# A change to a kernel

A Trainium2 kernel in Tile. Each change is traced through the code before it is run; then its result is given, and at the end why.

## The inputs

The reference program's inputs, by name, type and shape:

~~~text
x: float32 [4, 256, 256]
ctx_512: float32 [4, 64, 64]
g_xattn: float32 [4]
g_ffn: float32 [4]
L0_xattn_Wq: float32 [2048, 256]
L0_xattn_w_kc_q: float32 [16, 128, 192]
L0_xattn_w_kc_kv: float32 [16, 128, 64]
L0_xattn_W_qr: float32 [16, 192, 64]
L0_xattn_W_kr: float32 [16, 64, 64]
L0_xattn_Wo: float32 [256, 2048]
L0_ffn_gate_w: float32 [16, 256]
L0_ffn_gate_b: float32 [16]
L0_ffn_w1: float32 [16, 176, 256]
L0_ffn_b1: float32 [16, 176]
L0_ffn_w2: float32 [16, 256, 176]
L0_ffn_b2: float32 [16, 256]
L0_ffn_w3: float32 [16, 176, 256]
L0_ffn_b3: float32 [16, 176]
L0_ffn_ws1: float32 [352, 256]
L0_ffn_bs1: float32 [352]
L0_ffn_ws2: float32 [256, 352]
L0_ffn_bs2: float32 [256]
L0_ffn_ws3: float32 [352, 256]
L0_ffn_bs3: float32 [352]
L1_xattn_Wq: float32 [2048, 256]
L1_xattn_w_kc_q: float32 [16, 128, 192]
L1_xattn_w_kc_kv: float32 [16, 128, 64]
L1_xattn_W_qr: float32 [16, 192, 64]
L1_xattn_W_kr: float32 [16, 64, 64]
L1_xattn_Wo: float32 [256, 2048]
L1_ffn_w1: float32 [1024, 256]
L1_ffn_b1: float32 [1024]
L1_ffn_w2: float32 [256, 1024]
L1_ffn_b2: float32 [256]
L2_xattn_Wq: float32 [256, 256]
L2_xattn_Wkv_expand: float32 [512, 64]
L2_xattn_Wout: float32 [256, 256]
L2_ffn_weight: float32 [256, 256]
L2_ffn_bias: float32 [256]
L3_xattn_Wq: float32 [256, 256]
L3_xattn_Wkv_expand: float32 [512, 64]
L3_xattn_Wout: float32 [256, 256]
L3_ffn_gate_w: float32 [256, 8]
L3_ffn_w_gate_up: float32 [8, 256, 1024]
L3_ffn_w_down: float32 [8, 512, 256]
L3_ffn_shared_gate_up: float32 [256, 1024]
L3_ffn_shared_down: float32 [512, 256]
~~~

## The kernel

This version passes the check below. Parts that the changes do not touch are left out, as marked.

~~~python
# ... lines 1 to 5 stand in the diff
from concourse import mybir
from concourse.masks import make_identity
from concourse._compat import with_exitstack
F32 = mybir.dt.float32
BF16 = mybir.dt.bfloat16
F16 = mybir.dt.float16
I32 = mybir.dt.int32
U32 = mybir.dt.uint32
AF = mybir.ActivationFunctionType
ALU = mybir.AluOpType
AX = mybir.AxisListType
P = 128
B, S, D = 4, 256, 256
T = B * S
NT = T // P
TH = 512
NG = T // TH
TPG = TH // P
L, DC = 64, 64
NH, DK, CQ, CQH, R = 16, 128, 192, 96, 64
NP = NH // 2
NQ = NH // 4
# ... lines 28 to 31 left out
ROUND = 12582912.0
# ... lines 33 to 38 left out
def _blocks(experts, keep):
    return (T * keep + experts * (P - 1)) // P
# ... lines 41 to 57 left out
def tile_flamingo(ctx: ExitStack, tc: tile.TileContext, a: dict, out: bass.AP):
    nc = tc.nc
    const = ctx.enter_context(tc.tile_pool(name="const", bufs=1))
    sb = ctx.enter_context(tc.tile_pool(name="sb", bufs=2))
    dram = ctx.enter_context(tc.tile_pool(name="dram", bufs=1, space=bass.MemoryType.DRAM))
    psum = ctx.enter_context(tc.tile_pool(name="psum", bufs=2, space=bass.MemoryType.PSUM))
    def ps_mm():
        return psum.tile([P, 512], F32, tag="mm", name="mm", bufs=4)
    def ps_wide():
        return psum.tile([P, 2, 512], F32, tag="wide", name="wide", bufs=2)
    def t4(shape, name, dtype=F32):
        return sb.tile(shape, dtype, tag="t4", name=name, bufs=6)
    def region(tag, cols, name):
        return sb.tile([P, cols], F32, tag=tag, name=name, bufs=1)
    class Carver:
        def __init__(self, *regions):
            self.left = list(regions)
        def __call__(self, shape, dtype=F32):
            n = int(np.prod(shape[1:]))
            words = n if dtype in (F32, I32) else (n + 1) // 2
            i = next(i for i, r in enumerate(self.left) if r.shape[1] >= words)
# ... lines 79 to 87 left out
    def small(shape, name, bufs=3, dtype=F32):
        return sb.tile(shape, dtype, tag=name, name=name, bufs=bufs)
# ... lines 90 to 105 left out
    ident = const.tile([P, P], F32, tag="ident", name="ident")
    make_identity(nc, ident)
    ones = const.tile([P, P], F32, tag="ones", name="ones")
# ... lines 109 to 128 left out
    block = take(NB0)
# ... lines 130 to 137 left out
    before = take(P, left16)
# ... lines 139 to 141 left out
    ident16 = const.tile([P, P], BF16, tag="ident16", name="ident16")
# ... lines 143 to 163 left out
    def head_attention(layer, quant):
        def pieces(w):
            made = whole(a[f"L{layer}_q_out"])(w)
# ... lines 167 to 187 left out
    at = [0, 0]
# ... lines 189 to 191 left out
            w = sb.tile([P, 2048], F32, tag="C", name=f"w_{name}", bufs=C_SLOTS)
# ... lines 193 to 197 left out
    def forward(n):
        for _ in range(min(n, len(waiting))):
            waiting.pop(0)[1]()
    def ready(name):
        while any(name == of for of, _ in waiting):
# ... lines 203 to 210 left out
        for name, parts, at, n in (("w13", P, 0, W0U), ("w2", R2, W0U, 2 * D)):
# ... lines 212 to 215 left out
    def load_experts3(lo, hi, after=None):
# ... lines 217 to 250 left out
    def prepare():
# ... lines 252 to 267 left out
        ps = ps_mm()
# ... lines 269 to 272 left out
        ps = ps_mm()
# ... lines 274 to 297 left out
        yield
    sums0 = [dram.tile([T + P, D], F32, tag=f"sums0{i}", name=f"sums0{i}") for i in range(2)]
    sums3 = [dram.tile([T + P, D], F32, tag="sums3", name="sums3")]
    def zeroed(rows, zeros):
        nc.sync.dma_start(out=rows.rearrange("(p r) d -> p (r d)", p=P), in_=zeros[:, : rows.shape[0] * D // P])
    def tiled(rows, layer):
        order = "(p t) d -> p t d" if layer == 0 else "(t p) d -> p t d"
        return rows[:T].rearrange(order, t=NT)
# ... lines 306 to 308 left out
    def layernorm(g, scalar=False):
        mv = small([P, TPG, 2], "mv")
        for i in range(TPG):
            st = small([P, 6], "st")
            nc.vector.bn_stats(st, x[g * TPG + i])
            nc.vector.bn_aggr(mv[:, i, :], st)
        rstd = small([P, TPG], "rstd")
        nc.scalar.activation(rstd, mv[:, :, 1], AF.Sqrt, bias=eps)
        nc.vector.reciprocal(rstd, rstd)
        xn = []
        if scalar:
            shift = small([P, TPG], "shift")
            nc.vector.scalar_tensor_tensor(shift, mv[:, :, 0], -1.0, rstd, ALU.mult, ALU.mult)
        for i in range(TPG):
            n = sb.tile([P, D], F32, tag="xn", name="xn", bufs=6)
            if scalar:
                nc.scalar.activation(n, x[g * TPG + i], AF.Identity, bias=shift[:, i : i + 1], scale=rstd[:, i : i + 1])
                xn.append(n)
                continue
            kept["normal"] = nc.vector.tensor_scalar(
                n, x[g * TPG + i], mv[:, i, 0:1], rstd[:, i : i + 1], ALU.subtract, ALU.mult
            )
            xn.append(n)
        return xn
    def transposed(tiles, dtype=F32):
        xT = sb.tile([P, 2, TH], dtype, tag="xT", name="xT", bufs=2)
        for c in range(2):
            ps = ps_mm()
            for i, n in enumerate(tiles):
                nc.tensor.transpose(ps[:, i * P : (i + 1) * P], n[:, c * P : (c + 1) * P], ident)
            evacuate(xT[:, c, :], ps)
        return xT
    def normalised():
        out = []
        for g in range(NG):
            xn = layernorm(g)
            out.append((transposed(xn), xn))
        return out
    def mm2(ps, w, xT):
        for c in range(2):
            nc.tensor.matmul(ps, w(c), xT[:, c, :], start=(c == 0), stop=(c == 1))
    def exponentials(e, src):
        groups, n = e.shape[1], e.shape[2]
        mx = sb.tile([P, 16], F32, tag="mx", name="mx", bufs=3)[:, :groups]
        nc.vector.tensor_reduce(mx, src, AX.X, ALU.max)
        nc.vector.tensor_tensor(e, src, mx.unsqueeze(2).to_broadcast([P, groups, n]), ALU.subtract)
        nc.scalar.activation(e, e, AF.Exp)
    def weights(e):
        groups, n = e.shape[1], e.shape[2]
        sm = sb.tile([P, 16], F32, tag="sm", name="sm", bufs=3)[:, :groups]
        nc.vector.tensor_reduce(sm, e, AX.X, ALU.add)
        nc.vector.reciprocal(sm, sm)
        nc.gpsimd.tensor_tensor(e, e, sm.unsqueeze(2).to_broadcast([P, groups, n]), ALU.mult)
# ... lines 362 to 364 left out
    def transposed_pairs(e):
        aT = t4([P, NP, P], "attnT")
        ev = e.rearrange("p h l -> p (h l)")
        for half in range(2):
            ps = ps_mm()
            for i in range(4):
                pr = half * 4 + i
                nc.tensor.transpose(ps[:, i * P : (i + 1) * P], ev[:, pr * P : (pr + 1) * P], ident)
# ... lines 373 to 379 stand in the diff
            next(beside, None)
            if i < NT:
                made[i] = scores(i)
            if i >= 3:
                gated_add(i - 3, outs.pop(i - 3)[:, :D], gate)
            if 1 <= i <= NT:
# ... lines 386 to 391 stand in the diff
            made = first(i)
            if pending is not None:
                second(i - 1, pending)
            pending = made
        second(n - 1, pending)
    def fold_scores0():
        wqk = region("wqk", 2048, "wqk0")
        wide = wqk[:, :1024].rearrange("p (f i s d) -> p f i s d", f=NQ, i=2, s=2)
# ... lines 400 to 402 left out
        for f2 in range(NQ // 2):
            wides = [ps_mm() for _ in range(2)]
            rests = [ps_mm() for _ in range(2)]
# ... lines 406 to 445 left out
    def fold_queries0(f):
        w = loaded[f"L0_qk{f}"]
        w_q = w[:, :1024].rearrange("k (h d) -> k h d", h=4)
        w_kc = w[:, 1024:1792].rearrange("k (h q) -> k h q", h=4)
        for c in range(2):
            for up in range(2):
                ps = ps_mm()
# ... lines 453 to 462 left out
                nc.scalar.copy(
# ... lines 464 to 471 left out
    def fold_output(w_kv, parts):
# ... lines 473 to 475 left out
        for part in parts:
            w_o, n, done = part()
# ... lines 478 to 508 left out
    def latent_attend(qcT, wvo, gate, swapped=False, beside=iter(())):
# ... lines 510 to 551 left out
    def attention0(gate):
        xT = [transposed(layernorm(0))]
# ... lines 554 to 600 left out
        def rest_to_latent(f):
            sums[f, 1] = [ps_mm() for _ in range(2)]
            qrs = [made.pop(6 * f + 2 + g) for g in range(NG)]
            for s in range(2):
                for g in range(NG):
# ... lines 606 to 617 left out
        def finished(f, g):
            for up, ps in enumerate(sums.pop((f, g))):
                last.append(nc.scalar.copy(qcT[g][:, 2 * f + up, :], ps))
        wide = None
        later = prepare()
        last: list = []
        output = fold_output(w_kv0, [lambda: (w_o0, NH, lambda: None)])
        for n in range(6 * NQ + 2):
            f, m = divmod(n, 6)
            if n == 2:
                xT.append(transposed(layernorm(1)))
            if f < NQ:
# ... lines 630 to 632 left out
                if m % 3 == 1 and f >= NQ - 2:
                    next(output)
# ... lines 635 to 642 left out
            if n >= 6:
                next(later, None)
        tanh = nc.scalar.activation(tg, gates, AF.Tanh)
        tc.add_manual_dep(
            tanh.ins,
            last[-1].ins.name,
            mybir.DependencyInfo(mybir.DependencyClass.NoSync, mybir.DependencyReason.SCHED_ONLY),
            reason="its table is that of the exponentials",
# ... lines 651 to 653 left out
        s2 = kept["s2"] = sb.tile([P, 768], F32, tag="hits", name="s2", bufs=1)
# ... lines 655 to 658 left out
        latent_attend(qcT, wvo, gate, swapped=True)
        load_experts0(14, 16)
    def fold1():
        w_qr = ready("L1_qr")[:CQH].rearrange("q (s h r) -> q s h r", s=2, h=NH)
        inner = t4([P, NP, DK], "inner")
        for h8 in range(2):
            w_kcT = ready(f"L1_qk{h8}")[:CQH].rearrange("q (h s k) -> q h s k", h=NP, s=2)
            ps = ps_mm()
# ... lines 667 to 679 stand in the diff
        used("L1_qr")
        w_kr = ready("L1_kv")[:, NH * DC : NH * DC + NP * DC].rearrange("r (i d) -> r i d", i=NP)
        folded = t4([DK, NP, 2, DC], "folded")
        pss = [ps_mm() for _ in range(2)]
        for i in range(NP):
            for j, ps in enumerate(pss):
                rows = slice(j * R, (j + 1) * R)
                nc.tensor.matmul(
                    ps[:, i * DC : (i + 1) * DC], inner[rows, i, :], w_kr[rows, i, :], start=True, stop=True
                )
        for j, ps in enumerate(pss):
            evacuate(folded[:, :, j, :], ps.rearrange("k (i d) -> k i d", i=NP))
        folded = folded.rearrange("k i j d -> k (i j) d")
        yield
        weff = region("weff", 2048, "weff").rearrange("p (c n) -> p c n", c=2)
        for h8 in range(2):
            w_q = ready(f"L1_wq{h8}").rearrange("k (h d) -> k h d", h=NP)
            for c in range(2):
                ps = ps_mm()
# ... lines 699 to 704 left out
                        stop=True,
                    )
                evacuate(weff[:, c, h8 * 512 : (h8 + 1) * 512], ps)
                if c:
                    used(f"L1_wq{h8}")
                yield
        wvo = yield from fold_output(ready("L1_kv")[:, : NH * DC], streamed("L1_wo", 2048, NP))
        used("L1_kv")
# ... lines 713 to 719 stand in the diff
            yield
            xT = transposed(xn)
            for pr in range(NP):
                ps = ps_mm()
                mm2(ps, lambda c: weff[:, c, pr * P : (pr + 1) * P], xT)
                evacuate(qcT[g][:, pr, :], ps)
                if pr % 4 == 3:
                    yield
        for _ in queries(0):
            pass
        latent_attend(qcT, wvo, gate, beside=zip_longest(queries(1), ternary))
        for _ in ternary:
            pass
    def keys_values(layer, kbd, vbd):
        kept[layer] = kbd, vbd = (
# ... lines 735 to 737 left out
        w_kv = loaded[f"L{layer}"][:DC, 1024:1536]
        nc.gpsimd.memset(vbd, 0.0)
        yield
        for half in range(2):
            ps = ps_mm()
            kT = ps[:, : B * L].rearrange("p (b l) -> p b l", b=B)
            nc.tensor.matmul(kT, w_kv[:, half * P : (half + 1) * P], ctxT[:, :, 0, :], start=True, stop=True)
            if layer == 3:
                for i in range(4):
                    nc.scalar.mul(kbd[:, half, :, i, :], kT, which[:, i : i + 1])
                yield
                continue
            for b in range(B):
                nc.vector.tensor_tensor(
                    kbd[:, half, b],
                    kT[:, b : b + 1, :].to_broadcast([P, 4, L]),
                    which.unsqueeze(2).to_broadcast([P, 4, L]),
                    ALU.mult,
                )
        for b in range(B):
            ps = ps_mm()
# ... lines 759 to 762 left out
            for j in range(2):
                rows = slice(j * L, (j + 1) * L)
                if layer == 3:
                    nc.scalar.copy(vbd[rows, b, :, j, :], psv[rows, :, j, :])
                else:
                    evacuate(vbd[rows, b, :, j, :], psv[rows, :, j, :])
            yield
    def attention23(layer, gate, beside):
        kbd, vbd = kept.pop(layer)
        w = loaded[f"L{layer}"]
# ... lines 773 to 775 left out
        def queries(g):
            xn = layernorm(g, layer == 3)
            yield
            xT = transposed(xn)
            yield
            pss = [ps_mm() for _ in range(2)]
            for half, ps in enumerate(pss):
                mm2(ps, lambda c: w_q[:, c, half * P : (half + 1) * P], xT)
            for half, ps in enumerate(pss):
                nc.scalar.mul(xT[:, half, :], ps, 0.25)
            qT.append(xT)
        for _ in queries(0):
            pass
        def scores(t):
            g, i = divmod(t, TPG)
# ... lines 791 to 840 left out
            cT = sb.tile([P, 2 * P], F32, tag="xn", name="ctxTok", bufs=6)
# ... lines 842 to 865 left out
        for _ in beside:
            pass
    def chosen(xT, w, n, keep, bias, gate, cut):
# ... lines 869 to 908 left out
        yield
        return gated, mask
    def placed(mask, n, keep, nb, stride, number, cut, keeping):
        repeated = t4([P, 1024], "repeated")
        places16 = repeated[:, :512].bitcast(F16).rearrange("p (q t) -> p q t", t=NT)
        blocks16 = repeated[:, 512:].bitcast(F16)[:, : nb * NT].rearrange("p (b t) -> p b t", t=NT)
        number16 = cut([P, NT], F16)
        nc.gpsimd.tensor_copy(places16, place.unsqueeze(2).to_broadcast([P, P, NT]))
        nc.gpsimd.tensor_copy(blocks16, block16[:, :nb].unsqueeze(2).to_broadcast([P, nb, NT]))
        nc.gpsimd.tensor_copy(number16, number)
        order = [cut([P, NT, 8 + n]) for _ in range(2)]
# ... lines 920 to 925 left out
        ps = ps_mm()
        pos_ps = ps[:, : (NT + 1) * n].rearrange("p (t e) -> p t e", e=n)
        nc.tensor.matmul(pos_ps, before, m16, start=True, stop=False)
        for j in range(1, NT + 1):
            nc.tensor.matmul(pos_ps[:, j:, :], ones16, m16[:, : NT + 1 - j, :], start=False, stop=(j == NT))
        step, at = 1, 0
        while step < n:
            a_, b_ = order[at], order[1 - at]
            nc.vector.tensor_tensor(b_[:, :, 8:], a_[:, :, 8:], a_[:, :, 8 - step : 8 - step + n], ALU.add)
            step, at = 2 * step, 1 - at
        rank = cut([P, NT, n])
        nc.vector.tensor_tensor(rank, order[at][:, :, 8:], mask, ALU.mult)
        yield
# ... lines 939 to 945 left out
        nc.vector.tensor_tensor(
            per[:, :, :8],
            pos[:, NT, :].unsqueeze(2).to_broadcast([P, n, 8]),
            full.unsqueeze(1).to_broadcast([P, n, 8]),
            ALU.is_gt,
        )
        nc.vector.tensor_reduce(nblocks, per[:, :, :8], AX.X, ALU.add)
        nc.vector.tensor_tensor(
            per, nblocks.unsqueeze(1).to_broadcast([P, n, n]), upto[:, :n, :n], ALU.mult
        )
        nc.vector.tensor_reduce(ends, per, AX.X, ALU.add)
        nc.vector.tensor_tensor(first, ends, nblocks, ALU.subtract)
        place_of = cut([P, NT, n])
        nc.vector.scalar_tensor_tensor(
            place_of, first.unsqueeze(1).to_broadcast([P, NT, n]), float(P), pos[:, :NT, :], ALU.mult, ALU.add
        )
        yield
        dest = cut([P, keep * NT])
        rank2, place2 = (v.rearrange("p t e -> p (t e)") for v in (rank, place_of))
        for k in range(keep):
            nc.vector.scalar_tensor_tensor(own[:, k, :], rank2, float(k + 1), place2, ALU.is_equal, ALU.mult)
        nc.vector.tensor_reduce(dest, own.rearrange("p k (t e) -> p (k t) e", e=n), AX.X, ALU.add)
# ... lines 968 to 971 left out
        nc.vector.tensor_scalar(blk, dest, (1.0 - P) / 2, 1.0 / P, ALU.add, ALU.mult)
        nc.vector.tensor_scalar(blk, blk, ROUND, None, ALU.add)
        nc.vector.tensor_scalar(each, blk, ROUND, None, ALU.subtract)
        nc.vector.scalar_tensor_tensor(
            off16.rearrange("p k t -> p (k t)"), each, -float(P), dest, ALU.mult, ALU.add
        )
        yield
        hit = [cut([P, P, NT], F16) for _ in range(2)]
        val = [cut([P, nb, NT], F16) for _ in range(2)]
        ps = ps_mm()
        src = ps[:, :nb]
        for k in range(keep):
            h, v = hit[k % 2], val[k % 2]
            nc.vector.tensor_tensor(h, places16, off16[:, k : k + 1, :].to_broadcast([P, P, NT]), ALU.is_equal)
            nc.vector.tensor_tensor(v, blocks16, blk16[:, k : k + 1, :].to_broadcast([P, nb, NT]), ALU.is_equal)
            nc.vector.tensor_tensor(v, v, number16.unsqueeze(1).to_broadcast([P, nb, NT]), ALU.mult)
            for t in range(NT):
                nc.tensor.matmul(
                    src,
                    h[:, :, t],
                    v[:, :, t],
                    start=(k == 0 and t == 0),
                    stop=(k == keep - 1 and t == NT - 1),
                )
            yield
        none = cut([P, nb])
        scatter = keeping([P, nb], I32)
        gather = keeping([P, nb], I32)
        nc.vector.tensor_scalar(none, src, 0.0, spare, ALU.is_equal, ALU.mult)
        nc.vector.scalar_tensor_tensor(scatter, src, -1.0, none, ALU.add, ALU.add)
        listed = nc.vector.tensor_scalar(gather, scatter, T - 1, None, ALU.bitwise_and)
        passed = own.rearrange("p k m -> p (k m)").bitcast(F16)[:, : nb * n].rearrange("p (b e) -> p b e", e=n)
        expert = keeping([P, nb])
        offset = keeping([1, nb], I32)
        used_blocks = keeping([1, 1], I32)
        nc.vector.tensor_copy(used_blocks, ends[0:1, n - 1 : n])
        over = nc.vector.tensor_tensor(
            passed,
            block[:, :nb].unsqueeze(2).to_broadcast([P, nb, n]),
            ends.unsqueeze(1).to_broadcast([P, nb, n]),
            ALU.is_ge,
        )
# ... lines 1014 to 1020 stand in the diff
        for g, xn in enumerate(normal):
            for i, n in enumerate(xn):
                t = g * TPG + i
                nc.sync.dma_start(out=tiled(xd, layer)[:, t, :D], in_=n)
        return xd
    def with_weights(xd, layer, gated):
        nc.sync.dma_start(out=tiled(xd, layer)[:, :, D:], in_=gated)
    class Experts:
        def __init__(self, route, xd, n, nb, stride, width, chunk, sums, w, bias, hTs, between, rows, hot, room):
            self.gather, self.scatter, self.expert, self.offset, self.used = route
            self.xd, self.experts, self.nb, self.stride = xd, n, nb, stride
            self.width, self.chunk, self.n = width, chunk, width // chunk
            self.extra = 0 if bias is None else 1
            self.sums, self.w, self.bias, self.hTs = sums, w, bias, hTs
            self.between = between
            self.rows, self.hot, self.room = rows, hot, room
            self.held: list = []
            self.hits: dict = {}
            self.ring = [sb.tile([P, 4, D], F32, tag="xT", name="ring", bufs=2) for _ in range(2)]
            self.weight: dict = {}
            self.near: dict = {}
            self.xs: dict = {}
            self.at: dict = {}
            self.st: dict = {}
        def fetch(self, b):
            tag, bufs = ("xn", 6) if b < self.sure else ("low", 1)
            xs = sb.tile([P, 272 if b < self.sure else 512], F32, tag=tag, name="xs", bufs=bufs)[:, : D + self.experts]
            nc.gpsimd.indirect_dma_start(
                out=xs,
                out_offset=None,
                in_=self.xd,
                in_offset=bass.IndirectOffsetOnAxis(ap=self.gather[:, b : b + 1].bitcast(U32), axis=0),
            )
            self.xs[b] = xs
        def turn(self, b):
# ... lines 1056 to 1062 stand in the diff
                    n = min(8, self.sure - first)
                    if n > 0:
                        self.near[first // 8] = small([1, 8], "near", 2, I32)
                        behind(nc.vector.tensor_copy(self.near[first // 8][:, :n], self.offset[0:1, first : first + n]), copied)
            offset = self.near[b // 8][:, b % 8 : b % 8 + 1] if b < self.sure else self.offset[0:1, b : b + 1]
            n = self.experts
            own = small([P, E0], "own")
            at = D + self.width
            w = self.weight[b] = st[:, at : at + 1]
            nc.vector.scalar_tensor_tensor(
                own[:, :n],
                block[:, :n],
                self.expert[:, b : b + 1],
                self.xs.pop(b)[:, D:],
                ALU.is_equal,
                ALU.mult,
# ... lines 1079 to 1081 left out
            self.at[b] = nc.tensor.value_load(
                offset, min_val=0, max_val=self.stride * (self.w.shape[1] // self.stride - 1)
            )
        def up(self, b):
# ... lines 1086 to 1088 left out
            if self.bias is not None:
                nc.tensor.matmul(
                    ps[:, 0, : 2 * n], self.bias[1][:, b : b + 1].to_broadcast([96, P]), self.bias[0], start=True, stop=False
# ... lines 1092 to 1100 left out
                gate, lin = ps[:, 0, :n], ps[:, 0, n : 2 * n]
            else:
# ... lines 1103 to 1111 left out
                gate, lin = ps[:, 0, :n], ps[:, 1, :n]
            nc.scalar.activation(s, gate, AF.Silu)
            self.weighted = nc.vector.scalar_tensor_tensor(s, lin, self.weight.pop(b), s, ALU.mult, ALU.mult)
        def turn_hidden(self, b):
            st, f = self.st[b], self.chunk
            ps = ps_mm()
            k = f + self.extra
            for j in range(self.n):
                nc.tensor.transpose(ps[:k, j * P : (j + 1) * P], st[:, D + j * f : D + j * f + k], ident)
            hT = self.hTs(st, b)
            nc.scalar.copy(hT, ps[:k, : self.n * P])
            self.st[b] = st, hT
        def down(self, b):
            (st, hT), r = self.st.pop(b), self.at.pop(b) + 4 * self.width
            ps = ps_mm()
# ... lines 1127 to 1138 left out
            else:
                nc.scalar.copy(y, ps[:, :D])
            if b in self.hits:
                self.held.append((self.hits.pop(b), y))
                return
            nc.gpsimd.indirect_dma_start(
                out=self.sums[b % len(self.sums)],
                out_offset=bass.IndirectOffsetOnAxis(ap=self.scatter[:, b : b + 1].bitcast(U32), axis=0),
                in_=y,
                in_offset=None,
                compute_op=ALU.add,
            )
        def hit(self, b, room, after=None):
            base, step = self.rows
            row, at = small([P, 1], "row"), small([P, NT], "at")
            copied = nc.vector.tensor_copy(row, self.scatter[:, b : b + 1])
            if after is not None:
                behind(copied, after)
            nc.vector.tensor_scalar(at, base, row, -1.0 / step, ALU.subtract, ALU.mult)
            for h, first in room:
                n = h.shape[1]
                nc.vector.tensor_tensor(
                    h,
                    place.unsqueeze(1).to_broadcast([P, n, P]),
                    at[:, first : first + n].unsqueeze(2).to_broadcast([P, n, P]),
                    ALU.is_equal,
                )
            return room
        def add(self, held):
            for t in range(0, NT, 2):
                ps = ps_mm()
                for u in (t, t + 1):
                    for i, (hits, y) in enumerate(held):
                        h = next(h[:, u - v, :] for h, v in hits if v <= u < v + h.shape[1])
# ... lines 1173 to 1179 stand in the diff
                self.fetch(b)
            if not self.hot:
                self.blocks(0, sure, self.between, 4)
            used = nc.values_load(self.used, min_val=0, max_val=self.nb)
# ... lines 1184 to 1193 stand in the diff
                    self.fetch(i + ahead)
                b = last - self.hot + (i - last // 2) // 5
                if last == self.sure and i >= last // 2 and i % 5 == last // 2 % 5 and b < last:
                    self.hits[b] = self.hit(b, self.room(b), self.weighted)
                if i < last:
                    self.turn(i)
                if i >= first + 2:
                    self.turn_hidden(i - 2)
                if first < i <= last:
# ... lines 1203 to 1205 left out
                between(i)
    def behind(later, sooner):
        tc.add_manual_dep(
            later.ins,
            sooner.ins.name,
            mybir.DependencyInfo(mybir.DependencyClass.NoSync, mybir.DependencyReason.DATA),
            reason="not sooner",
        )
    def in_three(n, first, second, third):
        for i in range(n + 2):
            for k, f in enumerate((first, second, third)):
                if 0 <= i - k < n:
                    f(i - k)
    def ffn0(gate):
        normal = normalised()
        xT = [xt for xt, _ in normal]
        xd = stored([xn for _, xn in normal], 0, E0)
# ... lines 1223 to 1225 left out
        def routing():
            gated, mask = yield from chosen(xT, gate0, E0, K0, gate0_b, gate, cut)
            with_weights(xd, 0, gated)
            route.append((yield from placed(mask, E0, K0, NB0, W0, number0, cut, places)))
        steps = routing()
        next(steps)
        s13 = big[:, S13 : S13 + 4 * HS].rearrange("p (k c n) -> p k c n", k=2, c=2)
        s2 = kept.pop("s2").rearrange("p (f o) -> p f o", f=len(HS0))
        held: dict = {}
        def up(g, f):
            at, n = HS0[f]
            ps = ps_wide()
            for k in range(2):
                mm2(ps[:n, k, :], lambda c: s13[:, k, c, at : at + n], xT[g])
            if f % 2 == 0:
                held[g, f // 2] = t4([P, 2, TH], "shared")
            h = held[g, f // 2][:, f % 2, :]
            nc.scalar.activation(h[:n], ps[:n, 0, :], AF.Silu, bias=shared_b[:n, 0, f : f + 1])
            nc.vector.scalar_tensor_tensor(h[:n], ps[:n, 1, :], shared_b[:n, 1, f : f + 1], h[:n], ALU.add, ALU.mult)
            if f == len(HS0) - 1:
                nc.gpsimd.memset(h[n : n + 1], 1.0)
        def down(t):
            g, i = divmod(t, TPG)
# ... lines 1249 to 1261 stand in the diff
        units = [(up, 0, f) for f in range(3)] + [(up, 1, 0)]
# ... lines 1263 to 1270 stand in the diff
        for _ in steps:
            pass
        placing = route[0]
        expert = placing[2]
        choice = places([96, NB0], BF16)
        nc.vector.tensor_scalar(choice, expert[:96], expert_of, None, ALU.is_equal)
        def hTs(st, b):
            return st[: FC0 + 1, 440:696]
        fold = fold1()
# ... lines 1280 to 1286 stand in the diff
                    ended.append(end.value)
            forward(1)
        added, hits = [], []
        def collect():
            more = []
            for g in range(NG):
                for sums in sums0:
# ... lines 1294 to 1304 stand in the diff
            if i < 2:
                if not hits:
                    hits.append(region("wqk", 2048, "hits"))
                return [(hits[0][:, i * 1024 : (i + 1) * 1024].rearrange("p (t q) -> p t q", t=NT), 0)]
            most = sb.tile([P, 768], F32, tag="hits", name="hits", bufs=1)
            rest = sb.tile([P, 512], F32, tag="low", name="hits", bufs=1)[:, :D]
            return [(h.rearrange("p (t q) -> p t q", q=P), t) for h, t in ((most, 0), (rest, 6))]
        rows = block[:, :NT], float(NT)
        moe = Experts(
            placing, xd, E0, NB0, W0, F0, FC0, sums0, big[:, : E0 * W0], (bias_0, choice), hTs, between, rows, HOT0, room
# ... lines 1315 to 1318 left out
        kept["fold1"] = ended[0]
        load_experts3(0, EARLY3, added[-1])
    def ffn3(gate):
        normal = normalised()
        xT = [xt for xt, _ in normal]
        xd = stored([xn for _, xn in normal], 3, E3)
        cut = Carver(*(region(tag, 2048, "scratch3") for tag in ("weff", "wqk")))
        route: list = []
        def routing():
            gated, mask = yield from chosen(xT, gate3, E3, K3, None, gate, cut)
            with_weights(xd, 3, gated)
            route.append((yield from placed(mask, E3, K3, NB3, W3, number3, cut, cut)))
        steps = routing()
        next(steps)
        gu = loaded["L3_sgu"].rearrange("p (c k n) -> p c k n", c=2, k=2)
        dn = loaded["L3_sd"][:, :1024].rearrange("p (f o) -> p f o", f=4)
        held: dict = {}
        def up(g, f):
            ps = ps_wide()
            for k in range(2):
                mm2(ps[:, k, :], lambda c: gu[:, c, k, f * P : (f + 1) * P], xT[g])
            if f % 2 == 0:
                held[g, f // 2] = t4([P, 2, TH], "shared")
            h = held[g, f // 2][:, f % 2, :]
            nc.scalar.activation(h, ps[:, 0, :], AF.Silu)
            nc.vector.tensor_tensor(h, ps[:, 1, :], h, ALU.mult)
        def down(t):
            g, i = divmod(t, TPG)
            ps = ps_mm()
            for f in range(4):
                nc.tensor.matmul(
                    ps[:, :D],
                    held[g, f // 2][:, f % 2, i * P : (i + 1) * P],
# ... lines 1352 to 1355 left out
            gated_add(t, ps[:, :D], gate)
        units = [(up, 0, f) for f in range(4)] + [(up, 1, 0)]
        for t in range(TPG):
            units += [(down, t)] + ([(up, 1, t + 1)] if t < 3 else [])
        units += [(down, t) for t in range(TPG, NT)]
        for unit, *of in units:
            unit(*of)
            next(steps, None)
        for _ in steps:
# ... lines 1365 to 1373 left out
    def ternary(k):
        return loaded[f"L1_w{k}"][:, :1024].bitcast(BF16)
    def three_terms(terms, v, rest, scalar):
        nc.scalar.copy(terms[0], v)
        nc.vector.tensor_tensor(rest, v, terms[0], ALU.subtract)
        (nc.scalar.copy if scalar else nc.vector.tensor_copy)(terms[1], rest)
        nc.vector.tensor_tensor(terms[2], rest, terms[1], ALU.subtract)
    def ternary1():
        n = D * 1024
        sums = small([P, 2], "sums", 1)
        for k in range(2):
            part = small([P, 16], "part", 2)
            for i in range(4):
                done = nc.vector.tensor_reduce(
                    part[:, i * 4 : (i + 1) * 4],
                    loaded[f"L1_w{k + 1}"][:, i * 512 : (i + 1) * 512].rearrange("p (a b) -> p a b", a=4),
                    AX.X,
                    ALU.add,
                    apply_absolute_value=True,
                )
                behind(done, kept["normal"])
                yield
            nc.vector.tensor_reduce(sums[:, k : k + 1], part, AX.X, ALU.add)
        ps = ps_mm()
        nc.tensor.matmul(ps[:, :2], ones, sums, start=True, stop=True)
        thr = small([P, 2], "thr", 1)
        nthr = small([P, 2], "nthr", 1)
        nc.vector.tensor_scalar(thr, ps[:, :2], 1.0 / n, 0.7, ALU.mult, ALU.mult)
        nc.vector.tensor_scalar(nthr, thr, -1.0, None, ALU.mult)
        for k in range(2):
            for i in range(4):
                v = loaded[f"L1_w{k + 1}"][:, i * 512 : (i + 1) * 512]
                low = sb.tile([P, 512], F32, tag="low", name="low", bufs=1)
                nc.vector.tensor_scalar(low, v, nthr[:, k : k + 1], None, ALU.is_le)
                nc.vector.scalar_tensor_tensor(
                    ternary(k + 1)[:, i * 512 : (i + 1) * 512], v, thr[:, k : k + 1], low, ALU.is_ge, ALU.subtract
                )
                yield
    def ffn1(gate):
        b2_1 = output_bias("b2_1", a["L1_b2"].partition_broadcast(P))
        w1 = ternary(1).rearrange("p (c f) -> p c f", c=2)
        w2 = ternary(2).rearrange("p (f o) -> p f o", f=8)
        hidden = big[:, HIDDEN:].bitcast(BF16).rearrange("p (g k f t) -> p g k f t", g=NG, k=3, f=8)
        def inputs(g):
            two = sb.tile([P, 2, 2, TH], BF16, tag="xT", name="xT", bufs=2)
            more = t4([P, 1024], "more")
            third = more[:, :512].bitcast(BF16).rearrange("p (c t) -> p c t", c=2)
            xn = layernorm(g)
            for c in range(2):
                ps = ps_mm()
                for i, n in enumerate(xn):
                    nc.tensor.transpose(ps[:, i * P : (i + 1) * P], n[:, c * P : (c + 1) * P], ident)
                rest = more[:, 512:]
                nc.scalar.copy(two[:, 0, c, :], ps)
                nc.vector.tensor_tensor(rest, ps, two[:, 0, c, :], ALU.subtract)
                nc.scalar.copy(two[:, 1, c, :], rest)
                nc.vector.tensor_tensor(third[:, c, :], rest, two[:, 1, c, :], ALU.subtract)
            return two[:, 0], two[:, 1], third
        xT = [inputs(0)]
        def up(g):
            for f2 in range(4):
                if g == 0 and f2 == 1:
                    xT.append(inputs(1))
                h = t4([P, 2, TH], "h")
                for j in range(2):
                    f = 2 * f2 + j
                    ps = ps_mm()
                    for k, term in enumerate(xT[g]):
# ... lines 1442 to 1449 left out
                    nc.scalar.activation(h[:, j, :], ps, AF.Gelu, bias=b1_1[:, f : f + 1])
                three_terms([hidden[:, g, k, 2 * f2 : 2 * f2 + 2, :] for k in range(3)], h, h, f2 % 2 == 1)
            return hidden[:, g]
        def down(g, terms):
            for i in range(TPG):
                ps = ps_mm()
# ... lines 1456 to 1460 left out
                            w2[:, f, :],
                            start=(f == 0 and k == 0),
                            stop=(f == 7 and k == 2),
                        )
                y = sb.tile([P, D], F32, tag="xn", name="y", bufs=6)
                nc.vector.tensor_tensor(y, ps[:, :D], b2_1, ALU.add)
                gated_add(g * TPG + i, y, gate)
        in_turn(NG, up, down)
# ... lines 1469 to 1503 stand in the diff
        for i, n in enumerate(xn):
# ... lines 1505 to 1528 stand in the diff
        attention1,
        ffn1,
        lambda gate: keyed(2, gate),
        ffn2,
        lambda gate: keyed(3, gate),
        ffn3,
    ]
    for i, step in enumerate(steps):
        k = 4 * (i % 2) + i // 2
        if step is ffn1:
            kept["weights2"] = weights2(tg[:, 6:7])
        step(tg[:, k : k + 1])
    for i in range(4):
        rows = slice(i * T // 4, (i + 1) * T // 4)
        to, of = (v[rows].rearrange("(p r) d -> p (r d)", r=4) for v in (out, sums3[0]))
        engine = nc.scalar if i % 2 else nc.sync
        engine.dma_start(out=to, in_=of)
def _rope(length, dim):
    f32 = np.float32
    inv = f32(1.0) / np.power(f32(10000.0), np.arange(0, dim, 2, dtype=f32) / f32(dim))
    f = np.arange(length, dtype=f32)[:, None] * inv[None, :].astype(f32)
# ... lines 1550 to 1552 left out
def _layout(i):
    a = {
        "x": i["x"].reshape(T, D),
# ... lines 1556 to 1558 left out
    sin, cos = sin.T.reshape(2, CQH, S), cos.T.reshape(2, CQH, S)
# ... lines 1560 to 1565 left out
    for n in (0, 1):
# ... lines 1567 to 1577 left out
        wo = w["Wo"].T.reshape(NH, DK, D).transpose(1, 0, 2).reshape(DK, -1)
        if n == 0:
            a["L0_rk"], a["L0_kv"], a["L0_wo"] = rk, kv, wo
            wq = w["Wq"].reshape(NQ, 4, DK, D).transpose(0, 2, 1, 3).reshape(NQ, DK, -1)
            kc = w["w_kc_q"].reshape(NQ, 4, DK, CQ).transpose(0, 2, 1, 3).reshape(NQ, DK, -1)
            a["L0_qk"] = np.concatenate([wq, kc], axis=2)
# ... lines 1584 to 1598 left out
    a["L0_s13"] = np.concatenate([_halves(f[k].T) for k in ("ws1", "ws3")], axis=1)
    n = len(HS0) * P
    ws2 = np.pad(np.concatenate([f["ws2"].T, f["bs2"][None]]), ((0, n - HS - 1), (0, 0)))
# ... lines 1602 to 1662 left out
~~~

## The check

Each version is built for the chip and then run in the instruction-level simulator with its race detector on. The run must end, and the outputs must be finite and agree with the reference within bounds. A version can fail by a data race, a semaphore race, a deadlock, NaN or inf, wrong values, a read of memory that it has not written, or a refusal by the build. The simulator fills memory that was never written with NaN and refuses most reads of bytes that still belong to an earlier tile. Tile gives a tile its slot at its first write; tiles of one tag take their slots in the order in which the code first writes them, while other ready work may be reordered; a deadlock over slots is found when the kernel is built.

## Change 1, to the kernel above

~~~diff
--- before.py
+++ after.py
@@ -1,5 +1,5 @@
 from contextlib import ExitStack
-from itertools import zip_longest
+from itertools import chain, zip_longest
 import numpy as np
 import concourse.bass as bass
 import concourse.tile as tile
@@ -373,7 +373,7 @@
             nc.scalar.copy(aT[:, half * 4 : half * 4 + 4, :].rearrange("p i t -> p (i t)"), ps)
         return aT
     def gated_add(t, ps, gate):
-        nc.vector.scalar_tensor_tensor(x[t], ps, gate, x[t], ALU.mult, ALU.add)
+        return nc.vector.scalar_tensor_tensor(x[t], ps, gate, x[t], ALU.mult, ALU.add)
     def in_flight(scores, attend, gate, beside=iter(())):
         made, outs = {}, {}
         for i in range(NT + 3):
@@ -386,6 +386,10 @@
                 weights(made[i - 1])
             if 2 <= i < NT + 2:
                 outs[i - 2] = attend(i - 2, made.pop(i - 2))
+    def paired(steps):
+        for _ in steps:
+            next(steps, None)
+            yield
     def in_turn(n, first, second):
         pending = None
         for i in range(n):
@@ -667,13 +671,15 @@
             for i in range(4):
                 for s in range(2):
                     for j in range(2):
-                        nc.tensor.matmul(
+                        made = nc.tensor.matmul(
                             ps[j * R : (j + 1) * R, i * DK : (i + 1) * DK],
                             w_qr[:, s, h8 * NP + 2 * i + j, :],
                             w_kcT[:, 2 * i + j, s, :],
                             start=(s == 0),
                             stop=(s == 1),
                         )
+                        behind(made, kept["shared"])
+                        kept["inner"] = made
             evacuate(inner[:, h8 * 4 : h8 * 4 + 4, :].rearrange("r i k -> r (i k)"), ps)
             used(f"L1_qk{h8}")
             yield
@@ -713,7 +719,7 @@
         return weff, wvo
     def attention1(gate):
         weff, wvo = kept.pop("fold1")
-        ternary = ternary1()
+        ternary = paired(chain(ternary1(), quantised()))
         qcT = latents()
         def queries(g):
             xn = layernorm(g)
@@ -1014,7 +1020,7 @@
         behind(over, listed)
         nc.vector.tensor_reduce(expert, passed, AX.X, ALU.add)
         nc.vector.tensor_scalar(expert, expert, n - 1.0, None, ALU.min)
-        nc.vector.tensor_scalar(offset, expert[0:1], float(stride), None, ALU.mult)
+        kept["placed"] = nc.vector.tensor_scalar(offset, expert[0:1], float(stride), None, ALU.mult)
         return gather, scatter, expert, offset, used_blocks
     def stored(normal, layer, n):
         xd = dram.tile([T, D + n], F32, tag=f"xd{layer}", name=f"xd{layer}")
@@ -1056,7 +1062,9 @@
             st = t4([P, 1024], "blk")
             ps = ps_mm()
             for c in range(2):
-                nc.tensor.transpose(ps[:, c * P : (c + 1) * P], self.xs[b][:, c * P : (c + 1) * P], ident)
+                turned = nc.tensor.transpose(ps[:, c * P : (c + 1) * P], self.xs[b][:, c * P : (c + 1) * P], ident)
+                if b == 0 and self.hot:
+                    behind(turned, kept["inner"])
             copied = nc.vector.tensor_copy(st[:, :D], ps[:, :D])
             if b < self.sure:
                 for first in [b] * (b == 0) + [b + 4] * (b % 8 == 4):
@@ -1173,7 +1181,8 @@
                         at = (u - t) * D
                         nc.tensor.matmul(ps[:, at : at + D], h, y, start=(i == 0), stop=(i == len(held) - 1))
                 two = stream[:, t : t + 2, :]
-                nc.vector.tensor_tensor(two, ps.rearrange("p (u d) -> p u d", u=2), two, ALU.add)
+                done = nc.vector.tensor_tensor(two, ps.rearrange("p (u d) -> p u d", u=2), two, ALU.add)
+            return done
         def run(self, sure, collect=None):
             self.sure = sure
             for b in range(4):
@@ -1184,10 +1193,10 @@
             with tc.If(used > sure):
                 self.blocks(sure, self.nb, lambda i: None, 0)
             if self.hot:
+                self.between(-1)
                 self.blocks(0, sure, self.between, 4)
                 last = collect()
-                self.add(self.held)
-                last()
+                last(self.add(self.held))
         def blocks(self, first, last, between, ahead):
             for i in range(first, last + 2):
                 if i + ahead < last:
@@ -1249,13 +1258,16 @@
             ps = ps_mm()
             for f, (_, n) in enumerate(HS0):
                 n += f == len(HS0) - 1
-                nc.tensor.matmul(
+                kept["shared"] = nc.tensor.matmul(
                     ps[:, :D],
                     held[g, f // 2][:n, f % 2, i * P : (i + 1) * P],
                     s2[:n, f, :],
                     start=(f == 0),
                     stop=(f == len(HS0) - 1),
                 )
+            if t >= TPG:
+                behind(gated_add(t, ps[:, :D], gate), kept["placed"])
+                return
             y = sb.tile([P, D], F32, tag="xn", name="y", bufs=6)
             nc.scalar.mul(y, ps[:, :D], gate)
             nc.gpsimd.tensor_tensor(x[t], x[t], y, ALU.add)
@@ -1263,8 +1275,10 @@
         for t in range(TPG):
             units += [(down, t)] + ([(up, 1, t + 1)] if t < 2 else [])
         units += [(down, t) for t in range(TPG, NT)]
-        for unit, *of in units:
+        for i, (unit, *of) in enumerate(units):
             unit(*of)
+            if i > 2:
+                next(steps, None)
             if unit is up and of == [1, 2]:
                 load_experts0(12, 14)
             next(steps, None)
@@ -1280,7 +1294,7 @@
         ended = []
         paced[0] = True
         def between(i):
-            if (i == 0 or i > 4 and i % 4 == 1) and not ended:
+            if i % 5 == 4 and not ended:
                 try:
                     next(fold)
                 except StopIteration as end:
@@ -1294,11 +1308,13 @@
                     m = t4([P, TPG, D], "more")
                     nc.sync.dma_start(out=m, in_=tiled(sums, 0)[:, g * TPG : (g + 1) * TPG, :])
                     more.append(m)
-            def last():
+            def last(hot):
+                nc.gpsimd.tensor_tensor(more[2], more[2], more[3], ALU.add)
                 for t in range(0, NT, 2):
                     two, its = stream[:, t : t + 2, :], slice(t % TPG, t % TPG + 2)
-                    for m in more[t // TPG * 2 :][:2]:
+                    for m in more[: 2] if t < TPG else more[2:3]:
                         added.append(nc.vector.tensor_tensor(two, two, m[:, its, :], ALU.add))
+                        behind(added[-1], hot)
             return last
         def room(b):
             i = b - SURE0 + HOT0
@@ -1469,35 +1485,44 @@
         used("L1_w1")
         used("L1_w2")
         load_experts3(EARLY3, E3)
-    def weights2(gate):
+    def quantised():
         w = loaded["L2"][:, 1536:2048].rearrange("p (c d) -> p c d", c=2)
+        q16 = loaded["L2"][:, 1536:2048].bitcast(BF16).rearrange("p (c d q) -> p c d q", c=2, d=2)[:, :, :, :P]
         ws = small([P, 2], "ws", 1)
         inv = small([P, 2], "wsi", 1)
-        largest = nc.vector.tensor_reduce(ws, w, AX.X, ALU.max, apply_absolute_value=True)
-        behind(largest, kept["normal"])
+        behind(nc.vector.tensor_reduce(ws, w, AX.X, ALU.max, apply_absolute_value=True), kept["normal"])
         nc.vector.tensor_scalar(ws, ws, 1e-8, 1.0 / 127.0, ALU.max, ALU.mult)
         nc.vector.reciprocal(inv, ws)
-        wq = t4([P, 2, D], "wq")
         for c in range(2):
-            q = wq[:, c, :]
-            nc.vector.tensor_scalar(q, w[:, c, :], inv[:, c : c + 1], ROUND, ALU.mult, ALU.add)
+            q = w[:, c, :]
+            nc.vector.tensor_scalar(q, q, inv[:, c : c + 1], ROUND, ALU.mult, ALU.add)
             nc.vector.tensor_scalar(q, q, ROUND, 127.0, ALU.subtract, ALU.min)
-            nc.vector.tensor_scalar(q, q, -128.0, ws[:, c : c + 1], ALU.max, ALU.mult)
-        nc.vector.tensor_scalar(wq, wq, gate, None, ALU.mult)
+            nc.vector.tensor_scalar(q16[:, c], q.rearrange("p (d q) -> p d q", d=2), -128.0, None, ALU.max)
+        kept["quantised"] = q16, ws
+        yield
+    def weights2(gate):
+        q16, ws = kept.pop("quantised")
         kept_2 = sb.tile([P, 768], F32, tag="hits", name="kept_2", bufs=1)
-        wqT = kept_2[:, :512].rearrange("p (d o) -> p d o", d=2)
+        wqT = kept_2[:, :256].bitcast(BF16).rearrange("p (d o) -> p d o", d=2)
+        scale, bias = kept_2[:, 256:512], kept_2[:, 512:]
         ps = ps_mm()
+        flat = ps[:, :256].bitcast(BF16)
         for d in range(2):
             for c in range(2):
-                nc.tensor.transpose(
-                    ps[:, d * D + c * P : d * D + (c + 1) * P], wq[:, c, d * P : (d + 1) * P], ident
-                )
-        nc.scalar.copy(wqT.rearrange("p d o -> p (d o)"), ps)
-        bias_2 = kept_2[:1, 512:]
-        nc.sync.dma_start(out=bias_2, in_=a["L2_bias"].partition_broadcast(1))
-        nc.vector.tensor_scalar(bias_2, bias_2, gate[:1], None, ALU.mult)
-        return wqT, bias_2
+                nc.tensor.transpose(flat[:, d * D + c * P : d * D + (c + 1) * P], q16[:, c, d, :], ident16)
+        nc.scalar.copy(wqT.rearrange("p d o -> p (d o)"), flat)
+        nc.sync.dma_start(out=bias, in_=a["L2_bias"].partition_broadcast(P))
+        nc.gpsimd.tensor_scalar(bias, bias, gate, None, ALU.mult)
+        nc.vector.tensor_scalar(ws, ws, gate, None, ALU.mult)
+        spread = sb.tile([P, D], F32, tag="xn", name="spread", bufs=6)
+        for c in range(2):
+            nc.vector.tensor_scalar(spread[:, c * P : (c + 1) * P], ident, ws[:, c : c + 1], None, ALU.mult)
+        ps = ps_mm()
+        nc.tensor.matmul(ps[:, :D], ones, spread, start=True, stop=True)
+        nc.scalar.copy(scale, ps[:, :D])
+        return wqT, scale, bias
     def rounded(g):
+        bias = kept["weights2"][2]
         xn = layernorm(g, True)
         xs = small([P, TPG], "xs")
         xi = small([P, TPG], "xi")
@@ -1505,24 +1530,36 @@
             nc.vector.tensor_reduce(xs[:, i : i + 1], n, AX.X, ALU.max, apply_absolute_value=True)
         nc.vector.tensor_scalar(xs, xs, 1.0 / 127.0, 1e-12, ALU.mult, ALU.max)
         nc.vector.reciprocal(xi, xs)
+        whole_numbers = []
         for i, n in enumerate(xn):
             nc.vector.tensor_scalar(n, n, xi[:, i : i + 1], ROUND, ALU.mult, ALU.add)
-            nc.vector.tensor_scalar(n, n, ROUND, xs[:, i : i + 1], ALU.subtract, ALU.mult)
-        return xn
+            q = n.bitcast(BF16).rearrange("p (d q) -> p d q", d=2)[:, :, :P]
+            nc.vector.tensor_scalar(q, n.rearrange("p (d q) -> p d q", d=2), ROUND, None, ALU.subtract)
+            whole_numbers.append(q)
+        for i in range(TPG):
+            t = g * TPG + i
+            nc.gpsimd.tensor_tensor(x[t], x[t], bias, ALU.add)
+        return whole_numbers, xs
     def ffn2(gate):
         used("L2")
-        wqT, bias_2 = kept.pop("weights2")
-        for g in range(NG):
-            xqT = transposed(kept.pop("rounded") if g == 0 else rounded(g))
+        wqT, scale, _ = kept["weights2"]
+        for g, (xq, xs) in enumerate([kept.pop("rounded"), rounded(1)]):
+            xqT = sb.tile([P, 2, TH], BF16, tag="xT", name="xT", bufs=2)
+            for c in range(2):
+                ps = ps_mm()[:, : TH // 2].bitcast(BF16)
+                for i, q in enumerate(xq):
+                    nc.tensor.transpose(ps[:, i * P : (i + 1) * P], q[:, c, :], ident16)
+                nc.scalar.copy(xqT[:, c, :], ps)
             for i in range(TPG):
                 t = g * TPG + i
                 ps = ps_mm()
-                nc.tensor.matmul(ps[:, :D], ones[:1], bias_2, start=True, stop=False)
                 for d in range(2):
                     nc.tensor.matmul(
-                        ps[:, :D], xqT[:, d, i * P : (i + 1) * P], wqT[:, d, :], start=False, stop=(d == 1)
+                        ps[:, :D], xqT[:, d, i * P : (i + 1) * P], wqT[:, d, :], start=(d == 0), stop=(d == 1)
                     )
-                nc.vector.tensor_tensor(x[t], ps[:, :D], x[t], ALU.add)
+                y = sb.tile([P, D], F32, tag="xn", name="y", bufs=6)
+                nc.vector.scalar_tensor_tensor(y, ps[:, :D], xs[:, i : i + 1], scale, ALU.mult, ALU.mult)
+                nc.gpsimd.tensor_tensor(x[t], x[t], y, ALU.add)
     steps = [
         attention0,
         ffn0,
~~~

### Trace

1. Hunks in order.
- Import of `chain`; `gated_add` returns its instruction; new `paired`.
- `fold1`: `inner` matmuls go behind `kept["shared"]` and set `kept["inner"]`.
- `attention1`: `quantised()` is chained after `ternary1()`.
- `placed` sets `kept["placed"]`.
- `turn`: block 0's transposes go behind `kept["inner"]` when `hot`.
- `add` returns `done`; `run` calls `between(-1)` and `last(done)`.
- `ffn0.down` sets `kept["shared"]`; `t >= TPG` uses `gated_add` behind `kept["placed"]`.
- The `units` loop takes an extra `next(steps)` for `i > 2`.
- `between`: `i % 5 == 4`.
- `last`: `more[2] += more[3]` on GpSimd, adds behind `hot`.
- `quantised`: in-place rounding in `loaded["L2"]`, bf16 view `q16`.
- `weights2`: bf16 transposes, "hits" tile re-cut, `spread` ("xn"), two "mm" tiles.
- `rounded`: bf16 in place, `bias` added to `x`.
- `ffn2`: bf16 `xqT` ("xT"), `y` ("xn"), both groups rounded first.

2. Is `kept["placed"]` set before `down(4)`? Units: indices 0-3 are `up`, then 4 `down0`, 5 `up(1,1)`, 6 `down1`, 7 `up(1,2)`, 8 `down2`, 9 `down3`, 10 `down4`. Calls to `next` before index 10: 1 + 3 + 7·2 = 18. `placed` yields 3 + `keep` times in the printed lines and `chosen` at least once, so 5 + K0 + further yields must be at most 18. `full` has 8 entries and T/128 = 8, which says nothing about K0. K0 and the body of `chosen` are left out, so the count cannot be closed.

3. `kept["shared"]` is written in every `down`, before `fold = fold1()`. `between(-1)`: -1 % 5 = 4, so `next(fold)` runs h8=0 and sets `kept["inner"]` before `blocks(0, ...)` reaches `turn(0)`. The `If` arm starts at b = `sure`, so it never reads the name. In `ffn3`, `turn(0)` reads it only if `hot`, and it is still set. All three edges point back in program order, which makes no cycle among them.

4. `between` at i = 4, 9, 14, ... only paces the fold. `kept["fold1"] = ended[0]` follows lines 1315-1318, which are left out. `inner` is now first written after the `If`, one "t4" slot as before.

5. `last`: `more` is [g0 s0, g0 s1, g1 s0, g1 s1]. t=0,2 add `more[0]` and `more[1]` at `its` 0:2 and 2:4. t=4,6 add `more[2]`, which now holds both sums. The totals match the old code, and the GpSimd operands are in SBUF.

6. `paired` consumes two steps per yield. `ternary1` yields 16 times, `quantised` once. `for _ in ternary: pass` drains it, so `kept["quantised"]` exists before `weights2` at `ffn1`.

7. Layout of `q16`: 512 words = 1024 bf16, c=2, d=2, q=256, cut to 128. `q16[:, c, d]` starts at word c·256 + d·128 and covers 64 words. Its source `q[d]` starts at the same word and covers 128. Output element j lies at byte 2j, input j at byte 4j: one ascending pass never overwrites an unread input.

8. Does a perf mode break that? The Trainium skill, "VectorE: DVE Perf Modes", says a single-source `tensor_scalar` in SBUF can split on the outermost non-unit dim, and warns that partly overlapping output then misbehaves. Here that dim is d=2 on both sides. Port 0 reads and writes inside words 0-127, port 1 inside 128-255. The measured fault needs one port to write what the other has yet to read; `d=2` in both rearranges removes it. `rounded` has the same shape: `n` is 256 words, 512 bf16, d=2, q=256 cut to 128. Whether the builder refuses partial overlap, the Trainium skill does not say.

9. Values: (q − ROUND) min 127, max −128 gives integers in −128..127, exact in bf16. For activations |n·xi| ≤ 127, also exact. Sums reach at most 256·128·127 ≈ 4.2e6 < 2^24, exact in fp32.

10. `flat`: 256 words = 512 bf16; block (d,c) at d·256 + c·128, last end 512. The Trainium skill, "PSUM — Partial Sum Buffer", says a 2-byte transpose writes aligned pairs and never accumulates; starts and lengths here are even. All four blocks are written before the copy. `wqT` is 512 bf16 in words 0-255, `scale` 256-511, `bias` 512-767: disjoint and each fully written. In `ffn2` the PSUM view is 256 words = 512 bf16 = 4 × 128, copied to `xqT[:, c, :]` of 512. The contents of `ident16` are set in lines left out.

11. `scale`: `ws[p, c]` belongs to output row c·128 + p, as the old transposes show. `spread[p, c·128+j] = ident[p,j]·ws[p,c]`; `ones.T @ spread` gives `ws[j,c]` at column c·128 + j on every partition. `ws *= gate` precedes it, and `inv` was taken earlier. So y = sum · xs[token] · gate·ws[o], with one PSUM input. `gate` is `tg[:, 6:7]`: step 3 gives k = 4 + 1 = 5 for `ffn2`, hence this needs resolving. For i=3 the step is `ffn1` (k=5); `ffn2` is i=5, k = 4 + 2 = 6. It agrees.

12. Bias: `layernorm` reads `x[t]` before the add, and Tile orders the write after those reads. `kept["weights2"]` is set at i=3 and no longer popped, so `rounded(0)` finds it. The call that fills `kept["rounded"]` is left out; it must follow the attention adds of tiles 0-3 for the old code too.

13. "xn" slots, `bufs=6`. `[kept.pop("rounded"), rounded(1)]` is built first: 4 + 4 tiles written in code order before group 0's transposes. Tiles 5 and 6 take free slots; 7 and 8 wait for group 0's tiles to release. That release needs the transposes (TensorE, "mm" slot, no "xn"), which do not depend on `rounded(1)`. Other ready work may be reordered, so they can run first. `xqT` needs an "xT" slot; its copies come after each `ps` fills, and two "mm" slots of four suffice. Group 0's four tiles then release, 7 and 8 are written.

14. `y` for g=0: four slots hold group 1, two are free, and each `y` releases after the GpSimd add. Those adds need no slot. `xs` has 3 buffers and two are live. `spread` releases after its matmul. No cycle appears.

15. "xT": two `xqT` in two slots, smaller than the fp32 tile. `weights2` holds its "mm" tiles only until the copies. Space does not grow.

16. Weighing: no printed line gives a fault. Open points are the yield count of step 2 and the changed pacing of the fold, both resting on unprinted lines. The riskiest new access is the in-place fp32 to bf16 write `q16[:, c]`, closed by the matching `d=2` split in `q.rearrange("p (d q) -> p d q", d=2)`. Next is the eight-tile demand on six "xn" slots, closed by transposes that need none. The version is expected to pass.

Verdict before the run: it passes the check (chance of passing: 66 in 100).

### Result

The version passed the check. It also gave the right result on a Trainium2 chip.

## Why change 1 passed

A near version deadlocked:

~~~text
DeadlockException: Deadlock detected!
Tile xs_2064 (needed by I-2067, InstDMACopy from kernel.py::1053) is waiting for a slot of tag 'xn' of pool 'sb' (bufs=6); all of that tag's slots are held by xs_1687, xs_1691, xs_1695, xs_1699, xs_2014, xs_2037.
Tile blk_1722 (needed by I-1717, BassTileConditionalBlock from kernel.py::1190) is waiting for a slot of tag 't4' of pool 'sb' (bufs=6); only 1 of that tag's slots is held (by inner_1665), but this control-flow block can't start until as many are free as its body uses.
[cut]
~~~

From that version to this one (the hunks that bear on the fault; 4 others are left out):

~~~diff
--- before.py
+++ after.py
@@ -680,4 +680,5 @@
                         )
                         behind(made, kept["shared"])
+                        kept["inner"] = made
             evacuate(inner[:, h8 * 4 : h8 * 4 + 4, :].rearrange("r i k -> r (i k)"), ps)
             used(f"L1_qk{h8}")
@@ -1062,5 +1063,7 @@
             ps = ps_mm()
             for c in range(2):
-                nc.tensor.transpose(ps[:, c * P : (c + 1) * P], self.xs[b][:, c * P : (c + 1) * P], ident)
+                turned = nc.tensor.transpose(ps[:, c * P : (c + 1) * P], self.xs[b][:, c * P : (c + 1) * P], ident)
+                if b == 0 and self.hot:
+                    behind(turned, kept["inner"])
             copied = nc.vector.tensor_copy(st[:, :D], ps[:, :D])
             if b < self.sure:
@@ -1191,4 +1194,5 @@
                 self.blocks(sure, self.nb, lambda i: None, 0)
             if self.hot:
+                self.between(-1)
                 self.blocks(0, sure, self.between, 4)
                 last = collect()
@@ -1290,5 +1294,4 @@
         ended = []
         paced[0] = True
-        next(fold)
         def between(i):
             if i % 5 == 4 and not ended:
~~~

The weak place is the `tc.If(used > sure)` block in `run`, and where the fold's `inner` tile, a "t4" tile, is first written relative to it. The message gives the rule: such a block "can't start until as many are free as its body uses".

The near version ran `next(fold)` in `ffn0` ahead of `run`. `inner` was then written before the block and held one of the six "t4" slots (`inner_1665`). `inner` is read only in later fold steps, which `between` drives from `self.blocks(0, sure, ...)` after the block. The block waited for that slot, and the slot could be released only after the block. The "xn" line is likely the consequence: six `xs` tiles had been fetched and none was turned.

This version drops `next(fold)` and calls `self.between(-1)` under `if self.hot:`, after the block. Since -1 % 5 = 4, the first fold step runs there. "t4" tiles are first written in code order, so `inner` comes after the block's `blk` tiles. The original kernel was protected in the same way: its first step came at `i == 0`, after the block.

In this version the `kept["inner"]` edge also needs that call before `turn(0)`.

The trace in hindsight. Step 8 is wrong in its last sentence: the Trainium skill, "VectorE: DVE Perf Modes", does say that the compiler back end's in-place validity check treats a partial overlap as invalid wherever a 2-port mode could engage. Step 11 first gives k = 5 for `ffn2` and then corrects it to 6. Step 4 held the deciding fact, "`inner` is now first written after the `If`", but treated it as routine: it never counted the block's "t4" need, and step 16 ranked the in-place bf16 write and the "xn" demand higher. Step 3's -1 % 5 = 4 and step 2's 18 calls recount correctly.

Steps 2, 4, 10 and 12 rested on left-out lines. The pass settles the yield count of step 2, the fold's completion in step 4, the builder's acceptance of the overlap in step 8, and the eight tiles on six "xn" slots in step 13. The right result on the chip supports step 8's port argument for these inputs.

To carry over. When a change moves a generator step or a tile's first write across a `tc.If` block, list the tiles of each tag that are written before the block, not used in it and last read after it, and check that they leave free the slots that the block's body needs.
